# A change to a kernel

A Trainium2 kernel in Tile for eight cores. Each change is traced through the code before it is run; then its result is given, and at the end why.

## The inputs

From the reference program:

~~~python
kernel_name = 'mk_vit_tower_d1_tok_img256_e98e00'
~~~

The reference program's inputs, by name, type and shape, before any split over the cores:

~~~text
x: bfloat16 [4, 64, 512, 64]
L0_tok_W: bfloat16 [256, 1152]
L0_attn_Wq: bfloat16 [256, 256]
L0_attn_bq: bfloat16 [256]
L0_attn_Wk: bfloat16 [256, 256]
L0_attn_bk: bfloat16 [256]
L0_attn_Wv: bfloat16 [256, 256]
L0_attn_bv: bfloat16 [256]
L0_attn_decay: bfloat16 [256]
L0_attn_ln1_g: bfloat16 [256]
L0_attn_ln1_b: bfloat16 [256]
L0_attn_W1: bfloat16 [1024, 256]
L0_attn_b1: bfloat16 [1024]
L0_attn_W2: bfloat16 [256, 1024]
L0_attn_b2: bfloat16 [256]
L0_attn_ln2_g: bfloat16 [256]
L0_attn_ln2_b: bfloat16 [256]
L0_ffn_router_w: bfloat16 [8, 256]
L0_ffn_w1: bfloat16 [8, 256, 256]
L0_ffn_b1: bfloat16 [8, 256]
L0_ffn_w2: bfloat16 [8, 256, 256]
L0_ffn_b2: bfloat16 [8, 256]
~~~

## The kernel

This version passes the check below. Lines that stand in the diff are not repeated here, as marked.

~~~python
# ... lines 1 to 3 stand in the diff
BF = mybir.dt.bfloat16
F32 = mybir.dt.float32
ACTF = mybir.ActivationFunctionType
ALU = mybir.AluOpType
GROUPS = [list(range(8))]
EPS = 1e-5
NCH = 4
EVEN = [("r", 0), ("r", 2), ("r", 4), ("r", 6), ("r", 8), ("i", 2), ("i", 4), ("i", 6)]
ODD = [("r", 1), ("r", 3), ("r", 5), ("r", 7), ("i", 1), ("i", 3), ("i", 5), ("i", 7)]
def input_shard_spec():
# ... lines 14 to 30 stand in the diff
    x = ins["x"]
    pe, act, dve, pool, sp = nc.tensor, nc.scalar, nc.vector, nc.gpsimd, nc.sync
    import contextlib
    with contextlib.ExitStack() as es:
        const = es.enter_context(tc.sbuf_pool(name="const", bufs=1))
        work = es.enter_context(tc.sbuf_pool(name="work", bufs=2))
        small = es.enter_context(tc.sbuf_pool(name="small", bufs=4))
        ps_mm = es.enter_context(tc.psum_pool(name="ps_mm", bufs=3))
        ps_tr = es.enter_context(tc.psum_pool(name="ps_tr", bufs=2))
        ps_tk = es.enter_context(tc.psum_pool(name="ps_tk", bufs=3))
        early_cm = tc.sbuf_pool(name="early", bufs=1)
        early = early_cm.__enter__()
        def etile(shape, dt, name):
            return early.tile(shape, dt, name=name)
        def ctile(shape, dt, name):
# ... lines 46 to 54 stand in the diff
        xst = etile([128, 64, 4, 32], BF, "xst")
        xs = etile([128, 4, 4, 17, 32], BF, "xs")
        xv = x[0].rearrange("c (m h r) v -> h c m (r v)", h=2, r=4)
        for q in range(4):
            for h in range(2):
                (sp if h == 0 else act).dma_start(
                    out=xst[h * 64:(h + 1) * 64, q * 16:(q + 1) * 16].rearrange("c m r v -> c m (r v)"),
                    in_=xv[h, :, q * 16:(q + 1) * 16])
        xe = ctile([128, 32], BF, "xe")
        for h in range(2):
            pool.dma_start(out=xe[h * 64:(h + 1) * 64], in_=x[0, :, 511, :])
        wnat = {}
        for nm in ("Wk", "Wv", "Wq"):
            wnat[nm] = etile([128, 2, 256], BF, nm + "n")
            pool.dma_start(out=wnat[nm][:], in_=ins["L0_attn_" + nm].rearrange("(a p) k -> p a k", p=128))
        vrow = etile([48, 128], BF, "vrow")
        vecs = [("decay", "L0_attn_decay", 2), ("bq", "L0_attn_bq", 2), ("bk", "L0_attn_bk", 2),
                ("bv", "L0_attn_bv", 2), ("g1", "L0_attn_ln1_g", 2), ("be1", "L0_attn_ln1_b", 2),
                ("g2", "L0_attn_ln2_g", 2), ("be2", "L0_attn_ln2_b", 2), ("b1", "L0_attn_b1", 8),
                ("eb1", "L0_ffn_b1", 16)]
        vcol = {}
        row = 0
        for i, (nm, key, n) in enumerate(vecs):
            vcol[nm] = row
            src = ins[key]
            src = (src.rearrange("e f -> (e f)") if len(src.shape) == 2 else src).rearrange("(a p) -> a p", p=128)
            (sp if i % 2 else pool).dma_start(out=vrow[row:row + n, :], in_=src)
            row += n
        NV = row
        b2row = ctile([1, 256], BF, "b2row")
        sp.dma_start(out=b2row[:], in_=ins["L0_attn_b2"].rearrange("(o k) -> o k", o=1))
        eb2 = ctile([8, 256], BF, "eb2")
        sp.dma_start(out=eb2[:], in_=ins["L0_ffn_b2"][:, :])
        rwn = etile([8, 256], BF, "rwn")
        sp.dma_start(out=rwn[:], in_=ins["L0_ffn_router_w"][:, :])
        w1n = etile([128, 8, 256], BF, "w1n")
        sp.dma_start(out=w1n[:], in_=ins["L0_attn_W1"].rearrange("(a p) k -> p a k", p=128))
        w2n = etile([128, 2, 1024], BF, "w2n")
        sp.dma_start(out=w2n[:], in_=ins["L0_attn_W2"].rearrange("(a p) k -> p a k", p=128))
        ew1 = ctile([128, 8, 2, 256], BF, "ew1")
        ew2 = ctile([128, 8, 2, 256], BF, "ew2")
        sp.dma_start(out=ew1[:], in_=ins["L0_ffn_w1"].rearrange("e (a p) k -> p e a k", p=128))
# ... lines 97 to 116 stand in the diff
            if evac_n[0] % 2:
                act.copy(o, i)
            else:
                dve.tensor_copy(o, i)
        wT = etile([128, 8, 256], BF, "wT")
        wp = etile([128, 2, 16, 64], BF, "wp")
        wv = wtok[:].rearrange("p a (k c) -> p a k c", c=64)
        for a in range(2):
            dve.tensor_copy(wp[:, a, 0:5], wv[:, a, 0:9:2])
            dve.tensor_copy(wp[:, a, 5:8], wv[:, a, 11:16:2])
            dve.tensor_copy(wp[:, a, 8:12], wv[:, a, 1:8:2])
            dve.tensor_copy(wp[:, a, 12:16], wv[:, a, 10:17:2])
        for cp in range(4):
            pt = ps_tr.tile([128, 2, 256], BF, name="pt", tag="tr")
            for k in range(2):
                ch = cp * 2 + k
                for a in range(2):
                    pe.transpose(pt[:, k, a * 128:(a + 1) * 128],
                                 wp[:, a, 2 * ch:2 * ch + 2].rearrange("p t c -> p (t c)"), ident[:])
            evac(wT[:, cp * 2:cp * 2 + 2], pt[:])
        weff = etile([128, 4, 2, 256], BF, "weff")
        for rp in range(2):
            pA = ps_mm.tile([128, 2, 256], F32, name="pA", tag="mm")
            pB = ps_mm.tile([128, 2, 256], F32, name="pB", tag="mm")
            for k in range(2):
                r = rp * 2 + k
                for par, pp in ((0, pA), (1, pB)):
                    for c in range(4):
                        ch = par * 4 + c
                        pe.matmul(pp[:, k], lhsT=kmat[:, ch * 4 + r], rhs=wT[:, ch], start=c == 0, stop=c == 3)
            sA = work.tile([128, 2, 256], F32, name="sA", tag="sA")
            act.copy(sA[:], pA[:])
            dve.tensor_add(weff[:, rp * 2:rp * 2 + 2, 0], sA[:], pB[:])
            dve.tensor_sub(weff[:, rp * 2:rp * 2 + 2, 1], sA[:], pB[:])
        ptv = ps_tr.tile([128, 48], BF, name="ptv", tag="tr")
        pe.transpose(ptv[:, 0:NV], vrow[0:NV, :], ident[0:NV, 0:NV])
        vec = ctile([128, 48], F32, "vec")
        dve.tensor_copy(vec[:, 0:NV], ptv[:, 0:NV])
        def V(nm, i):
            return vec[:, vcol[nm] + i:vcol[nm] + i + 1]
        def transpose_w(dst, blocks):
            for b0 in range(0, len(blocks), 4):
                pt = ps_tr.tile([128, 4, 128], BF, name="pt", tag="tr")
                for k, s in enumerate(blocks[b0:b0 + 4]):
                    pe.transpose(pt[:, k], s, ident[:])
                evac(dst[:, b0:b0 + 4], pt[:])
        wT_qkv = {}
        for nm in ("Wk", "Wv", "Wq"):
            t = ctile([128, 4, 128], BF, nm + "T")
# ... lines 166 to 174 stand in the diff
        rwT = ctile([128, 2, 8], BF, "rwT")
        dve.tensor_copy(rwT[:], prw[:])
        dpow = ctile([128, 2, 2048], BF, "dpow")
        dec = ctile([128, 2, 512], F32, "dec")
        dlo = etile([128, 2, 64], F32, "dlo")
        dhi = etile([128, 2, 32], F32, "dhi")
        for m in range(2):
            dve.tensor_copy(dec[:, m], V("decay", m).to_broadcast([128, 512]))
            pool.tensor_copy(dlo[:, m, 0:1], V("decay", m))
            pool.memset(dhi[:, m, 0:1], 1.0)
            n = 1
            while n < 64:
                pool.tensor_scalar(dlo[:, m, n:2 * n], dlo[:, m, 0:n], dlo[:, m, n - 1:n], None, op0=ALU.mult)
                n *= 2
            pool.tensor_copy(dhi[:, m, 1:2], dlo[:, m, 63:64])
            n = 1
            while n < 32:
# ... lines 192 to 217 stand in the diff
                    pe.transpose(pt[:, i], src(i)[:, m * 128:(m + 1) * 128], ident[:])
                pv = pt[:].rearrange("p i (nl v) -> p i nl v", v=32) if perm else pt[:].rearrange("p a b -> p (a b)")
                if gname is None:
# ... lines 221 to 232 stand in the diff
                for k in range(2):
                    n_mm = 0
                    for s in range(2):
                        i = ip * 2 + k + s
                        lo = 4 * j + (1 if i == 4 else 0)
                        for r in range(4):
# ... lines 239 to 277 stand in the diff
        pe.transpose(pc[:], cend[:], ident_f[:])
        csend = ctile([2, 128], F32, "csend")
        dve.tensor_copy(csend[:], pc[:])
        cbuf = ctile([2, 9, 128], F32, "cbuf")
        crecv = ctile([2, 8, 128], F32, "crecv")
# ... lines 283 to 288 stand in the diff
        csel = ctile([2, 128], F32, "csel")
        odd = nc.vector.snap(pid % 2)
        slot = nc.vector.snap(pid * odd, min_val=0, max_val=7)
        dve.tensor_copy(csel[:], cbuf[:, bass.ds(slot, 1), :].rearrange("p o f -> p (o f)"))
        pc2 = ps_tr.tile([128, 2], F32, name="pc2", tag="tr")
# ... lines 294 to 348 stand in the diff
                for k2 in range(2):
                    i = ip * 2 + k2
                    for k in range(8):
                        pe.matmul(p[:, k2], lhsT=g1T[:, k, i * 128:(i + 1) * 128],
# ... lines 353 to 371 stand in the diff
            lg = small.tile([128, 4, 8], F32, name="lg", tag="lg")
            dve.tensor_copy(lg[:], pl[:])
            top = small.tile([128, 4, 8], F32, name="top", tag="top")
            for i in range(4):
                dve.max(top[:, i], lg[:, i])
            ex = small.tile([128, 4, 8], F32, name="ex", tag="ex")
# ... lines 378 to 392 stand in the diff
            dve.reciprocal(S2[:], S2[:])
# ... lines 394 to 431 stand in the diff
                                                     remote_sem=cc.sems[0], repeat="R p f -> S p R f")
                cc.wait_inc(cc.sems[0], inc, acquire=[every[:]])
            for b in range(4):
# ... lines 435 to 442 stand in the diff
~~~

## The check

Each version is built for the chip and then run in the instruction-level simulator with its race detector on. The run must end, and the outputs must be finite and agree with the reference within bounds. A version can fail by a data race, a semaphore race, a deadlock, NaN or inf, wrong values, a read of memory that it has not written, or a refusal by the build. The simulator fills memory that was never written with NaN and refuses most reads of bytes that still belong to an earlier tile. Tile gives a tile its slot at its first write; tiles of one tag take their slots in the order in which the code first writes them, while other ready work may be reordered; a deadlock over slots is found when the kernel is built.

## Change 1, to the kernel above

~~~diff
--- before.py
+++ after.py
@@ -1,3 +1,4 @@
+import ml_dtypes
 import numpy as np
 import concourse.bass as bass
 from concourse import mybir
@@ -14,17 +15,18 @@
     return {"x": (("core_a", "core_b"), None, None, "hbm")}
 def _col(item):
     return item[1] * 64 + (576 if item[0] == "i" else 0)
-def _dft_table():
-    t = np.zeros((128, 8, 4, 2), np.float32)
+def _dft_blocks():
+    t = np.zeros((2, 64, 8, 4, 2, 64), np.float32)
     items = EVEN + ODD
+    eye = np.eye(64, dtype=np.float32)
     for ch in range(8):
         for a in range(2):
             kind, f = items[2 * ch + a]
             for r in range(4):
                 for h in range(2):
                     th = 2 * np.pi * f * (h * 4 + r) / 16
-                    t[a * 64:(a + 1) * 64, ch, r, h] = (np.cos(th) if kind == "r" else -np.sin(th)) / 4
-    return t.reshape(128, 64)
+                    t[a, :, ch, r, h] = eye * ((np.cos(th) if kind == "r" else -np.sin(th)) / 4)
+    return t.reshape(128, 32 * 128).astype(ml_dtypes.bfloat16)
 def kernel(tc, ins, outs):
     nc = tc.nc
     out = outs[0]
@@ -46,9 +48,9 @@
             return const.tile(shape, dt, name=name)
         wtok = etile([128, 2, 1152], BF, "wtok")
         sp.dma_start(out=wtok[:], in_=ins["L0_tok_W"].rearrange("(a p) k -> p a k", p=128))
-        coef = etile([128, 64], F32, "coef")
-        coef_d = nc.inline_tensor(_dft_table(), name="dft_table")
-        act.dma_start(out=coef[:], in_=coef_d[:, :])
+        kmat = etile([128, 32, 128], BF, "kmat")
+        kmat_d = nc.inline_tensor(_dft_blocks(), name="dft_blocks")
+        act.dma_start(out=kmat[:].rearrange("p a b -> p (a b)"), in_=kmat_d[:, :])
         ident_d = nc.inline_tensor(np.eye(128, dtype=np.float32), name="ident_tab")
         ident_f = ctile([128, 128], F32, "ident_f")
         act.dma_start(out=ident_f[:], in_=ident_d[:, :])
@@ -97,20 +99,10 @@
         sp.dma_start(out=ew2[:], in_=ins["L0_ffn_w2"].rearrange("e (a p) k -> p e a k", p=128))
         ident = ctile([128, 128], BF, "ident")
         dve.tensor_copy(ident[:], ident_f[:])
-        stack = etile([128, 64], BF, "stack")
-        dve.tensor_add(stack[:], ident_f[:, 0:64], ident_f[:, 64:128])
-        kmat = etile([128, 32, 128], BF, "kmat")
-        for ch in range(8):
-            (dve if ch % 2 == 0 else pool).tensor_tensor(
-                out=kmat[:, ch * 4:(ch + 1) * 4].rearrange("p r (h c) -> p (r h) c", h=2),
-                in0=stack[:].unsqueeze(1).to_broadcast([128, 8, 64]),
-                in1=coef[:, ch * 8:(ch + 1) * 8].unsqueeze(2).to_broadcast([128, 8, 64]),
-                op=ALU.mult)
         ones = ctile([1, 128], BF, "ones")
         dve.memset(ones[:], 1.0)
         mhalf = ctile([128, 4], F32, "mhalf")
         dve.memset(mhalf[:], -0.5)
-        pool.tensor_copy(xs[:, :, 0, 16], xe[:].unsqueeze(1).to_broadcast([128, 4, 32]))
         evac_n = [0]
         def evac(o, i):
             evac_n[0] += 1
@@ -166,9 +158,7 @@
             transpose_w(t, [wnat[nm][:, m, k * 128:(k + 1) * 128] for k in range(2) for m in range(2)])
             wT_qkv[nm] = t
         w1T = ctile([128, 16, 128], BF, "w1T")
-        transpose_w(w1T, [w1n[:, m, k * 128:(k + 1) * 128] for k in range(2) for m in range(8)])
         w2T = ctile([128, 16, 128], BF, "w2T")
-        transpose_w(w2T, [w2n[:, m, k * 128:(k + 1) * 128] for k in range(8) for m in range(2)])
         prw = ps_tr.tile([128, 2, 8], BF, name="prw", tag="tr")
         for k in range(2):
             pe.transpose(prw[:, k], rwn[:, k * 128:(k + 1) * 128], ident[0:8, 0:8])
@@ -192,26 +182,26 @@
                 w = min(n, 31 - n)
                 pool.tensor_scalar(dhi[:, m, n + 1:n + 1 + w], dhi[:, m, 1:1 + w], dhi[:, m, n:n + 1], None, op0=ALU.mult)
                 n *= 2
-            pool.tensor_tensor(out=dpow[:, m].rearrange("p (v n) -> p v n", n=64),
-                               in0=dlo[:, m].unsqueeze(1).to_broadcast([128, 32, 64]),
-                               in1=dhi[:, m].unsqueeze(2).to_broadcast([128, 32, 64]), op=ALU.mult)
+            for j in range(NCH):
+                for i in range(4):
+                    pool.tensor_tensor(
+                        out=dpow[:, m, j * 512 + i * 128:j * 512 + (i + 1) * 128].rearrange("p (nl v) -> p nl v", nl=4),
+                        in0=dlo[:, m, 16 * j + i:16 * j + i + 13:4].unsqueeze(2).to_broadcast([128, 4, 32]),
+                        in1=dhi[:, m].unsqueeze(1).to_broadcast([128, 4, 32]), op=ALU.mult)
         hq = ctile([128, NCH, 4, 256], BF, "hq")
         rho = ctile([128, NCH, 4], F32, "rho")
         su1 = ctile([128, NCH, 4], F32, "su1")
         mu0 = ctile([128, NCH, 4], F32, "mu0")
         hT = ctile([128, 2, 2048], BF, "hT")
-        qT = ctile([128, 2, 2048], BF, "qT")
-        mem = ctile([128, 2, 2048], F32, "mem")
-        def stats(src, j, nm):
-            st = small.tile([128, 4, 6], F32, name="st", tag="st")
-            mv = small.tile([128, 4, 2], F32, name="mv", tag="mv")
-            for i in range(4):
-                dve.bn_stats(st[:, i], src(i))
-                dve.bn_aggr(mv[:, i], st[:, i])
-            return mv
+        qP = ctile([128, 2, 2048], BF, "qP")
+        qd = ctile([128, 2, 2048], BF, "qd")
+        rl = ctile([128, 2, 2048], BF, "rl")
+        mem = etile([128, 2, 2048], F32, "mem")
         def seq_view(t, m, j):
             return t[:, m].rearrange("p (v jj nl i) -> p jj i nl v", v=32, jj=4, nl=4)[:, j]
-        def to_feature(dst, src, gname, bname, dst_sl, perm=False):
+        def chunk_of(t, m, j):
+            return t[:, m, j * 512:(j + 1) * 512]
+        def to_feature(src, gname, bname, dst_sl, perm=False):
             for m in range(2):
                 pt = ps_tr.tile([128, 4, 128], BF, name="pt", tag="tr")
                 for i in range(4):
@@ -221,12 +211,30 @@
                     act.copy(dst_sl(m), pv)
                 else:
                     act.activation(dst_sl(m), pv, ACTF.Identity, bias=V(bname, m), scale=V(gname, m))
-        for j in range(NCH):
+        def stats(src, n=4):
+            st = small.tile([128, 4, 6], F32, name="st", tag="st")
+            mv = small.tile([128, 4, 2], F32, name="mv", tag="mv")
+            for i in range(n):
+                dve.bn_stats(st[:, i], src(i))
+            for i in range(n):
+                dve.bn_aggr(mv[:, i], st[:, i])
+            return mv
+        def rstd(mv, nm):
+            ve = small.tile([128, 4], F32, name="ve", tag="ve")
+            r = small.tile([128, 4], F32, name=nm, tag="rstd")
+            dve.tensor_scalar(ve[:], mv[:, :, 1], EPS, None, op0=ALU.add)
+            pool.tensor_tensor(out=r[:], in0=ve[:], in1=mhalf[:], op=ALU.pow)
+            return r
+        def tok(j):
             for i in range(4):
                 dve.tensor_copy(xs[:, :, i, 4 * j:4 * j + 4],
                                 xst[:, 16 * j + i:16 * j + i + 13:4].rearrange("p m r v -> p r m v"))
-        for j in range(NCH):
+            if j == 3:
+                dve.tensor_copy(xs[:, :, 0, 16], xe[:].unsqueeze(1).to_broadcast([128, 4, 32]))
+        def tok_mm(j):
             pts = []
+            st = small.tile([128, 4, 6], F32, name="st", tag="st")
+            mv = small.tile([128, 4, 2], F32, name="mv", tag="mv")
             for ip in range(2):
                 pt = ps_tk.tile([128, 2, 256], F32, name="ph", tag="tk")
                 pts.append(pt)
@@ -239,39 +247,66 @@
                             lhsT = xs[:, r, i % 4, lo:lo + 4].rearrange("p n v -> p (n v)")
                             pe.matmul(pt[:, k], lhsT=lhsT, rhs=weff[:, r, s], start=n_mm == 0, stop=n_mm == 7)
                             n_mm += 1
-            mv = stats(lambda i: pts[i // 2][:, i % 2], j, "a")
-            u1 = small.tile([128, 4], F32, name="u1", tag="u1")
-            ve = small.tile([128, 4], F32, name="ve", tag="ve")
-            r12 = small.tile([128, 4], F32, name="r12", tag="r12")
-            r1 = small.tile([128, 4], F32, name="r1", tag="r1")
-            dve.tensor_scalar(u1[:], mv[:, :, 1], 1.0 + EPS, EPS * EPS, op0=ALU.mult, op1=ALU.add)
-            dve.tensor_scalar(ve[:], mv[:, :, 1], EPS, None, op0=ALU.add)
+                for k in range(2):
+                    i = ip * 2 + k
+                    dve.bn_stats(st[:, i], pt[:, k])
+                    dve.bn_aggr(mv[:, i], st[:, i])
+            uv = small.tile([128, 2, 4], F32, name="uv", tag="uv")
+            rr = small.tile([128, 2, 4], F32, name="rr", tag="rr")
+            nmu = small.tile([128, 4], F32, name="nmu", tag="nmu")
+            dve.tensor_scalar(uv[:, 0], mv[:, :, 1], 1.0 + EPS, EPS * EPS, op0=ALU.mult, op1=ALU.add)
+            dve.tensor_scalar(uv[:, 1], mv[:, :, 1], EPS, None, op0=ALU.add)
+            pool.tensor_tensor(out=rr[:, 0], in0=uv[:, 0], in1=mhalf[:], op=ALU.pow)
+            pool.tensor_tensor(out=rr[:, 1], in0=uv[:, 1], in1=mhalf[:], op=ALU.pow)
             pool.tensor_copy(mu0[:, j], mv[:, :, 0])
-            pool.tensor_tensor(out=r12[:], in0=u1[:], in1=mhalf[:], op=ALU.pow)
-            pool.tensor_tensor(out=r1[:], in0=ve[:], in1=mhalf[:], op=ALU.pow)
-            dve.tensor_mul(su1[:, j], u1[:], r12[:])
-            dve.tensor_mul(rho[:, j], su1[:, j], r1[:])
-            for i in range(4):
-                dve.tensor_scalar(hq[:, j, i], pts[i // 2][:, i % 2], mv[:, i, 0:1], r12[:, i:i + 1],
-                                  op0=ALU.subtract, op1=ALU.mult)
-            to_feature(hT, lambda i: hq[:, j, i], "g1", "be1", lambda m: seq_view(hT, m, j), perm=True)
+            dve.scalar_tensor_tensor(nmu[:], mv[:, :, 0], -1.0, rr[:, 0], op0=ALU.mult, op1=ALU.mult)
+            for i in range(4):
+                act.activation(hq[:, j, i], pts[i // 2][:, i % 2], ACTF.Identity, bias=nmu[:, i:i + 1],
+                               scale=rr[:, 0, i:i + 1])
+            pool.tensor_tensor(out=su1[:, j], in0=uv[:, 0], in1=rr[:, 0], op=ALU.mult)
+            pool.tensor_tensor(out=rho[:, j], in0=su1[:, j], in1=rr[:, 1], op=ALU.mult)
+        def tok_t(j):
+            to_feature(lambda i: hq[:, j, i], "g1", "be1", lambda m: seq_view(hT, m, j), perm=True)
+        def proj_q(j):
+            for m in range(2):
+                pq = ps_mm.tile([128, 512], F32, name="pmm", tag="mm")
+                for k in range(2):
+                    pe.matmul(pq[:], lhsT=wT_qkv["Wq"][:, k * 2 + m], rhs=seq_view(hT, k, j), start=k == 0, stop=k == 1)
+                act.activation(chunk_of(qP, m, j), pq[:], ACTF.Identity, bias=V("bq", m))
+        def proj(nm, m, j):
+            p = ps_mm.tile([128, 512], F32, name="pmm", tag="mm")
+            for k in range(2):
+                pe.matmul(p[:], lhsT=wT_qkv[nm][:, k * 2 + m], rhs=hT[:, k, j * 512:(j + 1) * 512],
+                          start=k == 0, stop=k == 1)
+            return p
+        order = tc.manual_schedule(engines={mybir.EngineType.PE, mybir.EngineType.Activation, mybir.EngineType.DVE})
+        order.__enter__()
         for j in range(NCH):
-            def proj(nm, m):
-                p = ps_mm.tile([128, 512], F32, name="pmm", tag="mm")
-                for k in range(2):
-                    pe.matmul(p[:], lhsT=wT_qkv[nm][:, k * 2 + m], rhs=hT[:, k, j * 512:(j + 1) * 512],
-                              start=k == 0, stop=k == 1)
-                return p
+            tok(j)
+        tok_mm(0)
+        tok_mm(1)
+        tok_t(0)
+        tok_mm(2)
+        tok_t(1)
+        proj_q(0)
+        tok_mm(3)
+        tok_t(2)
+        proj_q(1)
+        transpose_w(w1T, [w1n[:, m, k * 128:(k + 1) * 128] for k in range(2) for m in range(8)])
+        tok_t(3)
+        for j in range(NCH):
             for m in range(2):
-                pk = proj("Wk", m)
+                pk = proj("Wk", m, j)
                 kT = work.tile([128, 512], BF, name="kT", tag="kT")
                 act.activation(kT[:], pk[:], ACTF.Identity, bias=V("bk", m))
-                pv = proj("Wv", m)
+                pv = proj("Wv", m, j)
                 kv = work.tile([128, 512], BF, name="kv", tag="kv")
                 dve.scalar_tensor_tensor(kv[:], pv[:], V("bv", m), kT[:], op0=ALU.add, op1=ALU.mult)
                 init = 0.0 if j == 0 else mem[:, m, j * 512 - 1:j * 512]
                 dve.tensor_tensor_scan(mem[:, m, j * 512:(j + 1) * 512], dec[:, m], kv[:], init,
                                        op0=ALU.mult, op1=ALU.add)
+        proj_q(2)
+        proj_q(3)
         pc = ps_tr.tile([2, 128], F32, name="pc", tag="tr")
         cend = small.tile([128, 2], F32, name="cend", tag="cend")
         dve.tensor_copy(cend[:], mem[:, :, 2047])
@@ -283,6 +318,15 @@
         with tc.collective(replica_groups=GROUPS, shared_outs=[crecv[:]], sems=1) as cc:
             inc = cc.remote_dma_broadcast_einops(crecv[:], csend[:], remote_sem=cc.sems[0], repeat="R p f -> S p R f")
             cc.wait_inc(cc.sems[0], inc, acquire=[crecv[:]])
+        transpose_w(w2T, [w2n[:, m, k * 128:(k + 1) * 128] for k in range(8) for m in range(2)])
+        def local_ret(j):
+            for m in range(2):
+                dve.tensor_mul(chunk_of(qd, m, j), chunk_of(qP, m, j), chunk_of(dpow, m, j))
+                (pool if j > 1 else dve).tensor_tensor(
+                    out=chunk_of(rl, m, j).rearrange("p (i nl v) -> p i nl v", i=4, nl=4), in0=seq_view(mem, m, j),
+                    in1=chunk_of(qP, m, j).rearrange("p (i nl v) -> p i nl v", i=4, nl=4), op=ALU.mult)
+        for j in range(NCH):
+            local_ret(j)
         dve.memset(cbuf[:, 0], 0.0)
         dve.tensor_copy(cbuf[:, 1:9], crecv[:])
         pid = nc.vector.partition_id()
@@ -294,55 +338,48 @@
         pe.transpose(pc2[:], csel[:], ident_f[0:2, 0:2])
         carry = ctile([128, 2], F32, "carry")
         dve.tensor_copy(carry[:], pc2[:])
-        for j in range(NCH):
-            for m in range(2):
-                pq = ps_mm.tile([128, 512], F32, name="pmm", tag="mm")
-                for k in range(2):
-                    pe.matmul(pq[:], lhsT=wT_qkv["Wq"][:, k * 2 + m], rhs=hT[:, k, j * 512:(j + 1) * 512],
-                              start=k == 0, stop=k == 1)
-                act.activation(qT[:, m, j * 512:(j + 1) * 512], pq[:], ACTF.Identity, bias=V("bq", m))
+        cdiag = ctile([128, 2, 128], BF, "cdiag")
+        for m in range(2):
+            dve.tensor_scalar(cdiag[:, m], ident[:], carry[:, m:m + 1], None, op0=ALU.mult)
         early_cm.__exit__(None, None, None)
         late = es.enter_context(tc.sbuf_pool(name="late", bufs=2, reuse_waits="tile"))
-        late1 = es.enter_context(tc.sbuf_pool(name="late1", bufs=1, reuse_waits="tile"))
-        def chunk_view(t, m, j):
-            return t[:, m].rearrange("p (v n) -> p v n", v=32)[:, :, 16 * j:16 * j + 16]
-        def stage1(j):
-            ret = late.tile([128, 2, 512], BF, name="ret", tag="ret")
-            for m in range(2):
-                mc = late.tile([128, 32, 16], F32, name="mc", tag="mc")
-                dve.scalar_tensor_tensor(mc[:], chunk_view(dpow, m, j), carry[:, m:m + 1], chunk_view(mem, m, j),
-                                         op0=ALU.mult, op1=ALU.add)
-                pool.tensor_tensor(out=ret[:, m].rearrange("p (i nl v) -> p i nl v", i=4, nl=4),
-                                   in0=mc[:].rearrange("p v (nl i) -> p i nl v", i=4),
-                                   in1=seq_view(qT, m, j), op=ALU.mult)
-            px = ps_tr.tile([128, 4, 256], BF, name="px", tag="tr")
-            for i in range(4):
-                for m in range(2):
-                    pe.transpose(px[:, i, m * 128:(m + 1) * 128], ret[:, m, i * 128:(i + 1) * 128], ident[:])
+        def stage1(j, res):
             xt = late.tile([128, 4, 256], BF, name="xt", tag="xt")
-            for i in range(4):
-                dve.scalar_tensor_tensor(xt[:, i], hq[:, j, i], rho[:, j, i:i + 1], px[:, i],
-                                         op0=ALU.mult, op1=ALU.add)
-            mv = stats(lambda i: xt[:, i], j, "b")
-            r2 = small.tile([128, 4], F32, name="r2", tag="r12")
-            ve = small.tile([128, 4], F32, name="ve", tag="ve")
-            dve.tensor_scalar(ve[:], mv[:, :, 1], EPS, None, op0=ALU.add)
-            pool.tensor_tensor(out=r2[:], in0=ve[:], in1=mhalf[:], op=ALU.pow)
-            h2 = late.tile([128, 4, 256], BF, name="h2", tag="h2")
-            xx = late1.tile([128, 4, 256], F32, name="xx", tag="xx")
-            for i in range(4):
-                dve.tensor_scalar(h2[:, i], xt[:, i], mv[:, i, 0:1], r2[:, i:i + 1], op0=ALU.subtract, op1=ALU.mult)
+            for ip in range(2):
+                px = ps_tk.tile([128, 2, 256], F32, name="px", tag="tk")
+                for k in range(2):
+                    lo = j * 512 + (ip * 2 + k) * 128
+                    for m in range(2):
+                        o = px[:, k, m * 128:(m + 1) * 128]
+                        pe.matmul(o, lhsT=rl[:, m, lo:lo + 128], rhs=ident[:], start=True, stop=False)
+                        pe.matmul(o, lhsT=qd[:, m, lo:lo + 128], rhs=cdiag[:, m], start=False, stop=True)
+                for k in range(2):
+                    i = ip * 2 + k
+                    dve.scalar_tensor_tensor(xt[:, i], hq[:, j, i], rho[:, j, i:i + 1], px[:, k],
+                                             op0=ALU.mult, op1=ALU.add)
+            mv = stats(lambda i: xt[:, i])
+            r2 = rstd(mv, "r2")
+            xx = late.tile([128, 4, 256], F32, name="xx", tag="xx")
+            for i in range(4):
                 pool.tensor_scalar(xx[:, i], hq[:, j, i], su1[:, j, i:i + 1], mu0[:, j, i:i + 1],
                                    op0=ALU.mult, op1=ALU.add)
             pool.tensor_tensor(out=xx[:], in0=xx[:], in1=xt[:], op=ALU.add)
+            yield
+            h2 = late.tile([128, 4, 256], BF, name="h2", tag="h2")
+            for i in range(4):
+                dve.tensor_scalar(h2[:, i], xt[:, i], mv[:, i, 0:1], r2[:, i:i + 1], op0=ALU.subtract, op1=ALU.mult)
+            yield
             h2T = late.tile([128, 2, 512], BF, name="h2T", tag="h2T")
-            to_feature(h2T, lambda i: h2[:, i], "g2", "be2", lambda m: h2T[:, m])
+            to_feature(lambda i: h2[:, i], "g2", "be2", lambda m: h2T[:, m])
+            yield
             g1T = late.tile([128, 8, 512], BF, name="g1T", tag="g1T")
             for f in range(8):
                 p = ps_mm.tile([128, 512], F32, name="pmm", tag="mm")
                 for k in range(2):
                     pe.matmul(p[:], lhsT=w1T[:, k * 8 + f], rhs=h2T[:, k], start=k == 0, stop=k == 1)
                 act.activation(g1T[:, f], p[:], ACTF.Relu, bias=V("b1", f))
+                if f % 4 == 3:
+                    yield
             h1 = late.tile([128, 4, 256], F32, name="h1", tag="h1")
             for ip in range(2):
                 p = ps_tk.tile([128, 2, 256], F32, name="ptk", tag="tk")
@@ -353,19 +390,21 @@
                                   rhs=w2T[:, 2 * k:2 * k + 2].rearrange("p a b -> p (a b)"), start=k == 0, stop=False)
                     pe.matmul(p[:, k2], lhsT=ones[:], rhs=b2row[:], start=False, stop=True)
                 dve.tensor_add(h1[:, ip * 2:ip * 2 + 2], p[:], xx[:, ip * 2:ip * 2 + 2])
-            mv = stats(lambda i: h1[:, i], j, "c")
-            r3 = small.tile([128, 4], F32, name="r3", tag="r12")
-            ve = small.tile([128, 4], F32, name="ve", tag="ve")
-            dve.tensor_scalar(ve[:], mv[:, :, 1], EPS, None, op0=ALU.add)
-            pool.tensor_tensor(out=r3[:], in0=ve[:], in1=mhalf[:], op=ALU.pow)
+                if ip == 0:
+                    yield
+            mv = stats(lambda i: h1[:, i])
+            r3 = rstd(mv, "r3")
+            yield
             mt = late.tile([128, 4, 256], BF, name="mt", tag="mt")
             for i in range(4):
                 dve.tensor_scalar(mt[:, i], h1[:, i], mv[:, i, 0:1], r3[:, i:i + 1], op0=ALU.subtract, op1=ALU.mult)
-            mT = late.tile([128, 2, 512], BF, name="mT", tag="mT")
-            to_feature(mT, lambda i: mt[:, i], None, None, lambda m: mT[:, m])
-            acc = late.tile([128, 4, 256], F32, name="acc", tag="acc")
+            acc = late.tile([128, 4, 256], F32, name="acc", tag="acc", bufs=3)
             pool.tensor_tensor(out=acc[:], in0=h1[:], in1=mt[:], op=ALU.add)
-            pl = ps_tk.tile([128, 4, 8], F32, name="pl", tag="tk")
+            yield
+            mT = late.tile([128, 2, 512], BF, name="mT", tag="mT", bufs=3)
+            to_feature(lambda i: mt[:, i], None, None, lambda m: mT[:, m])
+            yield
+            pl = ps_tr.tile([128, 4, 8], F32, name="pl", tag="tr")
             for i in range(4):
                 for k in range(2):
                     pe.matmul(pl[:, i], lhsT=mT[:, k, i * 128:(i + 1) * 128], rhs=rwT[:, k], start=k == 0, stop=k == 1)
@@ -378,15 +417,16 @@
             dve.tensor_tensor(out=ex[:], in0=lg[:], in1=top[:, :, 0:1].to_broadcast([128, 4, 8]), op=ALU.subtract)
             th = small.tile([128, 4, 8], F32, name="th", tag="th")
             act.activation(th[:], ex[:], ACTF.Tanh, scale=-0.5)
+            cw = small.tile([128, 4, 8], F32, name="cw", tag="cw")
+            dve.tensor_tensor(out=cw[:], in0=lg[:], in1=top[:, :, 1:2].to_broadcast([128, 4, 8]), op=ALU.is_ge)
+            yield
             dve.tensor_scalar(ex[:], th[:], 1.0, None, op0=ALU.add)
             dve.reciprocal(ex[:], ex[:])
             dve.tensor_scalar(th[:], th[:], -1.0, 1.0, op0=ALU.mult, op1=ALU.add)
             dve.tensor_mul(ex[:], ex[:], th[:])
             S = small.tile([128, 4], F32, name="S", tag="S")
             S2 = small.tile([128, 4], F32, name="S2", tag="S2")
-            cw = small.tile([128, 4, 8], F32, name="cw", tag="cw")
             dve.reduce_sum(S[:], ex[:], axis=mybir.AxisListType.X)
-            dve.tensor_tensor(out=cw[:], in0=lg[:], in1=top[:, :, 1:2].to_broadcast([128, 4, 8]), op=ALU.is_ge)
             dve.tensor_mul(cw[:], cw[:], ex[:])
             dve.reduce_sum(S2[:], cw[:], axis=mybir.AxisListType.X)
             dve.scalar_tensor_tensor(S2[:], S[:], 1e-12, S2[:], op0=ALU.mult, op1=ALU.max)
@@ -394,38 +434,48 @@
             dve.tensor_tensor(out=cw[:], in0=cw[:], in1=S2[:].unsqueeze(2).to_broadcast([128, 4, 8]), op=ALU.mult)
             cwb = small.tile([128, 4, 8], BF, name="cwb", tag="cwb")
             dve.tensor_copy(cwb[:], cw[:])
+            yield
             pcT = ps_tr.tile([8, 4, 128], BF, name="pcT", tag="tr")
             for i in range(4):
                 pe.transpose(pcT[:, i], cwb[:, i], ident[:])
             cT = small.tile([8, 4, 128], BF, name="cT", tag="cT")
             act.copy(cT[:], pcT[:])
+            yield
             for ip in range(2):
                 p = ps_tk.tile([128, 2, 256], F32, name="ptk", tag="tk")
                 for k2 in range(2):
                     pe.matmul(p[:, k2], lhsT=cT[:, ip * 2 + k2], rhs=eb2[:], start=True, stop=True)
                 dve.tensor_add(acc[:, ip * 2:ip * 2 + 2], p[:], acc[:, ip * 2:ip * 2 + 2])
-            return dict(mT=mT, cw=cw, acc=acc)
-        def moe(j, st):
-            mT, cw, acc = st["mT"], st["cw"], st["acc"]
+            res[j] = (mT, cw, acc)
+        def moe(j, res):
+            mT, cw, acc = res.pop(j)
             ob = late.tile([128, 4, 256], BF, name="ob", tag="ob")
-            for e in range(8):
-                gT = late.tile([128, 2, 512], BF, name="gT", tag="gT")
-                for f in range(2):
-                    p = ps_mm.tile([128, 512], F32, name="pmm", tag="mm")
-                    for k in range(2):
-                        pe.matmul(p[:], lhsT=ew1[:, e, k, f * 128:(f + 1) * 128], rhs=mT[:, k], start=k == 0, stop=k == 1)
-                    act.activation(gT[:, f], p[:], ACTF.Gelu, bias=V("eb1", e * 2 + f))
-                for ip in range(2):
-                    p = ps_tk.tile([128, 2, 256], F32, name="ptk", tag="tk")
-                    for k2 in range(2):
-                        i = ip * 2 + k2
+            gts = {}
+            for e in range(9):
+                if e < 8:
+                    gT = late.tile([128, 2, 512], BF, name="gT", tag="gT", bufs=3)
+                    gts[e] = gT
+                    for f in range(2):
+                        p = ps_mm.tile([128, 512], F32, name="pmm", tag="mm")
                         for k in range(2):
-                            pe.matmul(p[:, k2], lhsT=gT[:, k, i * 128:(i + 1) * 128], rhs=ew2[:, e, k], start=k == 0, stop=k == 1)
-                    for k2 in range(2):
-                        i = ip * 2 + k2
-                        dst = ob if e == 7 else acc
-                        dve.scalar_tensor_tensor(dst[:, i], p[:, k2], cw[:, i, e:e + 1], acc[:, i],
-                                                 op0=ALU.mult, op1=ALU.add)
+                            pe.matmul(p[:], lhsT=ew1[:, e, k, f * 128:(f + 1) * 128], rhs=mT[:, k], start=k == 0, stop=k == 1)
+                        act.activation(gT[:, f], p[:], ACTF.Gelu, bias=V("eb1", e * 2 + f))
+                    yield
+                if e > 0:
+                    gT = gts.pop(e - 1)
+                    for ip in range(2):
+                        p = ps_tk.tile([128, 2, 256], F32, name="ptk", tag="tk")
+                        for k2 in range(2):
+                            i = ip * 2 + k2
+                            for k in range(2):
+                                pe.matmul(p[:, k2], lhsT=gT[:, k, i * 128:(i + 1) * 128], rhs=ew2[:, e - 1, k],
+                                          start=k == 0, stop=k == 1)
+                        for k2 in range(2):
+                            i = ip * 2 + k2
+                            dst = ob if e == 8 else acc
+                            dve.scalar_tensor_tensor(dst[:, i], p[:, k2], cw[:, i, e - 1:e], acc[:, i],
+                                                     op0=ALU.mult, op1=ALU.add)
+                    yield
             every = late.tile([128, 8, 4 * 256], BF, name="every", tag="every", bufs=1)
             with tc.collective(replica_groups=GROUPS, shared_outs=[every[:]], sems=1) as cc:
                 inc = cc.remote_dma_broadcast_einops(every[:], ob[:].rearrange("p a b -> p (a b)"),
@@ -435,8 +485,22 @@
                 for hf in range(2):
                     ov = out[b].rearrange("(hf v c nl i) d -> hf c nl v (i d)", hf=2, v=32, c=NCH, nl=4)[hf, j]
                     sp.dma_start(out=ov, in_=every[:, 2 * b + hf])
-        states = {0: stage1(0)}
-        for j in range(NCH):
-            if j + 1 < NCH:
-                states[j + 1] = stage1(j + 1)
-            moe(j, states.pop(j))
+        def weave(a, na, b, nb):
+            done = 0
+            for k in range(na):
+                next(a, None)
+                while done * na < (k + 1) * nb:
+                    next(b, None)
+                    done += 1
+            for _ in a:
+                pass
+            for _ in b:
+                pass
+        res = {}
+        weave(stage1(0, res), 13, stage1(1, res), 13)
+        weave(moe(0, res), 16, stage1(2, res), 13)
+        weave(moe(1, res), 16, stage1(3, res), 13)
+        for j in (2, 3):
+            for _ in moe(j, res):
+                pass
+        order.__exit__(None, None, None)
~~~

### Trace

1. The diff, in order.
   - `_dft_blocks` and `kmat`: a bf16 DRAM table [128, 4096] replaces `coef`, `stack` and eight multiplies.
   - The `xe` copy moves from Pool to DVE, in `tok(3)`.
   - The w1T and w2T transposes move later.
   - `dpow` changes layout. `qT` becomes `qP`; `qd` and `rl` are new; `mem` moves to `early`.
   - `rstd`, `tok`, `tok_mm`, `tok_t` and `proj_q` are new helpers; `stats` and `proj` are rewritten. `hq` is now normalised on ACT.
   - `manual_schedule` covers PE, Activation and DVE.
   - `local_ret` and `cdiag`: the carry is applied by matmul into `px` (tag "tk").
   - `stage1` and `moe` become generators. `acc`, `mT` and `gT` get 3 buffers, `xx` gets 2, and `pl` moves to "tr".
   - `weave` drives the generators; `order` exits last.

2. Table. `t[a, :, ch, r, h] = eye * (...)` uses integers and one slice on (2,64,8,4,2,64), leaving (64,64). The reshape puts partition at a*64+c and column at (ch*4+r)*128 + h*64 + c'. The removed multiply wrote `kmat[:, ch*4:(ch+1)*4]` as "p r (h c)" from a stacked identity, so the values agree. Source and destination are both bf16, so the HWDGE copy from ACT casts nothing. `coef` and `stack` have no printed reader left.

3. xs coverage. `tok_mm(0)` at i=4 has lo=1 and reads columns 1..4; column 4 is written by `tok(1)`. At j=3, lo=13 reads 13..16, and column 16 is written from `xe` in `tok(3)`. All four `tok` calls precede `tok_mm(0)` in the code, so neither read lacks a writer.

4. `tok_mm` numerics. `nmu` = mean * -1 * rr0; the activation gives x*rr0 + nmu = (x-mean)*rr0, the old `hq`. Bias and scale are [128,1] fp32 slices and the input is PSUM, all legal on ScalarE. `su1 = uv0*rr0` and `rho = su1*rr1` match the old products. The Pool operands are all SBUF. Its two PSUM tiles are last read by these activations, so in code order at most two of three "tk" slots are live.

5. Layouts. The `dpow` slice 16j+i : 16j+i+13 : 4 has four elements; at j=3, i=3 it is 51,55,59,63, inside 64. Chunk order is (i nl v) and each value is dlo[16j+4nl+i]*dhi[v]. `seq_view` decodes hT as v*64+j*16+nl*4+i and yields i, nl, v, so `proj_q` writes `qP` in that same order. `rl` multiplies `seq_view(mem)` by `qP` reshaped to (i nl v). `hq` partitions come from `"p n v -> p (n v)"`, thus (nl v); slice lo = j*512+i*128 of `rl` matches them.

6. Is `rhs=seq_view(hT, k, j)` legal with out `pq[:]`? It has partition plus three dims of 4, 4, 32 at element steps 1, 4, 64, and streams 512 columns into one bank. Partition stays in dim 0, as the Trainium skill's SBUF page demands. The output is flat while the operand is 3-D in the free space. Whether the builder compares more than counts is not printed, so a residual build risk stays open. The data is there: `tok_t(j)` writes exactly this view before `proj_q(j)`.

7. K/V projections need all of hT in sequence order. `tok_t(3)` precedes the loop. For j=1 the scan seed is mem column 511, written by j=0; for j=3, column 1535. `cend` reads column 2047 afterwards.

8. The carry through PE. Old: (dpow*carry + mem)*q, transposed. New: `rl` against `ident` plus `qd` against `cdiag[:, m]`, giving mem*q + dpow*q*carry, token on partition and feature on column. Both operands are bf16; rounding carry and each term to bf16 is near the old rounding of `ret`.
   Could `start=True` of the second column group spoil the first? `px` is 2*256*4 = 2048 bytes, one bank. The Trainium skill's PSUM page says first_mm clears bits, not data. Each group runs start then stop before the next begins, on disjoint columns, so finished sums survive.

9. Early pool. After `early_cm.__exit__`, `stage1` and `moe` name `rl`, `qd`, `hq`, `w1T`, `w2T`, `cdiag`, all const. `mem` is last read in `local_ret`, before the exit, on DVE and on Pool for j>1. `w1n` and `w2n` are read by transposes placed earlier. `late` opens with `reuse_waits="tile"`, so the Pool reads of `mem` are waited for by the tile that takes those bytes.

10. Space, per partition. Const: eight 8192-byte tiles 65536, four of 4096 plus qkv weights 19456, cbuf 4608, six of 512 = 3072, small ones about 1.5 KB: about 94200. `work` 8192; `small` about 2008*4 = 8032. `early`, `mem` included, is 88064. `late`: xt 4, xx 8, h2 4, h2T 4, g1T 16, h1 8, mt 4, acc 12, mT 6, ob 4, gT 6, every 16 = 92 KiB = 94208. The larger total is about 204600 bytes against about 208 KiB. It fits by about 8 KiB. PSUM is 3+2+3 = 8 banks, unchanged.

11. Yields. `stage1` has 12: xx, h2, h2T, two in g1T, ip 0, r3, acc, mT, cw, cwb, cT; 13 nexts finish it. `moe` has 1 + 7*2 + 1 = 16; the tail loop then runs its collective. `res.pop(0)` runs in the second weave, after the first has drained `stage1(0)` and `stage1(1)`. `res[2]` and `res[3]` are set before the last loop.

12. Slot cycle under fixed order? Every "mm", "tk" or "tr" tile is filled and read between the same two yields; in `stage1`, `ip=0` ends its `dve.tensor_add` before the yield. So no PSUM tile is held across a switch. `late` tags: during weave 1 only j=0 and 1 are live, two slots. `acc` and `mT`: `moe(0)` holds j=0, j=1 waits, j=2 takes the third; j=3 begins with `moe(1)`, after `moe(0)` ended. `gT`: at most e and e-1 are live, of three. `cw` has four tiles in four slots. `rstd` has at most one live per generator, of four. Each release precedes the next demand in code order, so that order is a valid schedule for the three fixed engines. Pool work, left free, depends only on earlier lines.

13. Collective wait. `local_ret` comes before `dve.tensor_copy(cbuf[:, 1:9], crecv[:])`, so DVE stalls after producing everything the exchange needs: `csend` is copied before the collective. `w2T` transposes feed nothing that the send waits for. No cycle between cores appears. Each `every` tile has one slot, and its stores read it after `wait_inc`; `moe` runs in the same j order on all cores.

14. `moe` order. At e=8 the last expert is 7: `ew2[:, 7]`, `cw[:, i, 7:8]`, and the destination is `ob`; earlier trips accumulate into `acc`. The sums match the old loop. `eb2` was added to `acc` before `res[j]` was set.

15. Weighing. Reads all have writers, the algebra matches, slots drain in order, and space fits. The riskiest new access is the strided `seq_view(hT, k, j)` moving operand; `tok_t(j)`, which writes the same view first, closes its data side. What remains open is builder acceptance of that shape and unseen rules of `manual_schedule`. The forecast is a pass.

Verdict before the run: it passes the check (chance of passing: 77 in 100).

### Result

The version passed the check.

## Why change 1 passed

A near version deadlocked:

~~~text
concourse.bass_interp.DeadlockException: Deadlock detected!
Tile acc_1570 (needed by I-1571, InstTensorTensor from kernel.py::402) is waiting for a slot of tag 'acc' (without tag= or offset=, a tile's tag is its name) of pool 'late' (bufs=2); all of that tag's slots are held by acc_1177, acc_1184.
Tile mT_1581 (needed by I-1587, InstTensorCopy from kernel.py::211) is waiting for a slot of tag 'mT' (without tag= or offset=, a tile's tag is its name) of pool 'late' (bufs=2); all of that tag's slots are held by mT_1186, mT_1199.
If the tiles on a line above must be live at the same time, raise bufs= for their tag or give some of them another tag.
[cut]
~~~

From that version to this one:

~~~diff
--- before.py
+++ after.py
@@ -399,8 +399,8 @@
             for i in range(4):
                 dve.tensor_scalar(mt[:, i], h1[:, i], mv[:, i, 0:1], r3[:, i:i + 1], op0=ALU.subtract, op1=ALU.mult)
-            acc = late.tile([128, 4, 256], F32, name="acc", tag="acc")
+            acc = late.tile([128, 4, 256], F32, name="acc", tag="acc", bufs=3)
             pool.tensor_tensor(out=acc[:], in0=h1[:], in1=mt[:], op=ALU.add)
             yield
-            mT = late.tile([128, 2, 512], BF, name="mT", tag="mT")
+            mT = late.tile([128, 2, 512], BF, name="mT", tag="mT", bufs=3)
             to_feature(lambda i: mt[:, i], None, None, lambda m: mT[:, m])
             yield
~~~

The easiest place to break is `weave(moe(0, res), 16, stage1(2, res), 13)`. At that point `res` has delivered `acc` and `mT` for j=0 to `moe(0)`, which keeps reading them, and j=1 stays stored in `res` until `moe(1)`. `stage1(2)` asks for a third tile of each tag, so `acc` and `mT` need `bufs=3`.

The interleaving makes the request early: `acc` is written in the generator's eighth segment. `done * na < (k + 1) * nb` runs that segment after nine of the 17 `moe(0)` segments (16 yields), while later expert sums still use the j=0 tile.

The near version has two slots. Its message shows that: `acc_1570` waits while `acc_1177` and `acc_1184` hold both, and `mT_1581` waits behind `mT_1186` and `mT_1199`. The message does not print j; these are likely j=2 waiting on j=0 and j=1. The listed tiles cannot be freed because `manual_schedule` likely keeps the rest of `moe(0)` and all of `moe(1)` behind the blocked work. The rule is in the message and in the code: as many slots as tiles live at once. In the next weave j=3 takes j=0's slot, so three suffice.

On a chip. No chip run of this version is shown, and a pass in the simulator leaves that open.

The trace in hindsight. The forecast was right. Step 12 decided it, with "j=2 takes the third"; the near version's message confirms that count. In step 10, "small ones about 1.5 KB" is an overcount: the printed small const tiles sum to 1016 bytes, so the total, before any padding of small tiles, is 204120 and the margin about 8,700 bytes. The conclusion stands.

The pass settles step 6's doubt over builder acceptance of `rhs=seq_view(hT, k, j)`, and step 15's over `manual_schedule`, whose rules are not printed and on which step 12 rests. Step 13 did not test whether a faster core's next push could overwrite a peer's `every` while its stores read it; the simulator reported no race.

To carry over. When generators are interleaved under a fixed engine order, count for each pool tag the tiles held by running generators plus those parked in a result table, at the segment where the next tile is first written, and compare that with `bufs`.
